# A change to a kernel

A Trainium2 kernel in raw Bass. Each change is traced through the code before it is run; then its result is given, and at the end why.

## The inputs

From the reference program:

~~~python
kernel_name = 'mk_gnn_ffn_d1_gnn_r64_4619fe'
_drawn_inputs = setup_inputs
def setup_inputs(seed: int=0):
    np.random.seed(seed)
    _w = jnp.asarray
    def _rec_inputs():
        import jax
        import jax.numpy as jnp
        _gk = jax.random.key(seed)
        x = -6.415e-05 + 1 * jax.random.normal(jax.random.fold_in(_gk, 1), (10000, 1024), jnp.float32)
        _s = jax.random.randint(jax.random.fold_in(_gk, 2), (1250,), 0, 10000, jnp.int32)
        _d = jax.random.randint(jax.random.fold_in(_gk, 3), (1250,), 0, 10000, jnp.int32)
        _loop = jnp.arange(10000, dtype=jnp.int32)
        src = jnp.concatenate([_s, _d, _loop])
        dst = jnp.concatenate([_d, _s, _loop])
        _o = jnp.argsort(dst, stable=True)
        src = src[_o]
        dst = dst[_o]
        return (x, src, dst)
    x, src, dst = _rec_inputs()
    def _L0_gnn_setup():
        import jax, jax.numpy as jnp
        import numpy as np
        N_NODES = 10000
        N_EDGES = 2500
        DIM = 1024
        key = jax.random.key(seed)
        k1, k2, k3 = jax.random.split(key, 3)
        x = jax.random.normal(k1, (N_NODES, DIM), dtype=jnp.float32)
        edge_index = jax.random.randint(k2, (2, N_EDGES), 0, N_NODES, dtype=jnp.int64)
        W = jax.random.normal(k3, (DIM, DIM), dtype=jnp.float32) * (1.0 / np.sqrt(DIM))
        b = jnp.zeros((DIM,), dtype=jnp.float32)
        return {'x': x, 'edge_index': edge_index, 'W': W, 'b': b}
    _L0_gnn_all = _L0_gnn_setup()
    _L0_gnn_in = {k: v for k, v in _L0_gnn_all.items() if k in ('W', 'b')}
    del _L0_gnn_all
    def _L0_ffn_setup():
        import jax, jax.numpy as jnp
        import numpy as np
        D_MODEL, D_FF, RANK = (1024, 64, 256)
        B, S = (4, 64)
        key = jax.random.key(seed)
        ks = jax.random.split(key, 7)
        return {'x': jax.random.normal(ks[0], (B, S, D_MODEL), dtype=jnp.float32), 'U1': jax.random.normal(ks[1], (D_MODEL, RANK), dtype=jnp.float32) * 0.02, 'V1': jax.random.normal(ks[2], (RANK, D_FF), dtype=jnp.float32) * 0.02, 'b1': jnp.zeros((D_FF,), dtype=jnp.float32), 'U2': jax.random.normal(ks[3], (D_FF, RANK), dtype=jnp.float32) * 0.02, 'V2': jax.random.normal(ks[4], (RANK, D_MODEL), dtype=jnp.float32) * 0.02, 'b2': jnp.zeros((D_MODEL,), dtype=jnp.float32)}
    _L0_ffn_all = _L0_ffn_setup()
    _L0_ffn_in = {k: v for k, v in _L0_ffn_all.items() if k in ('U1', 'V1', 'b1', 'U2', 'V2', 'b2')}
    del _L0_ffn_all
    return {'x': x, 'src': src, 'dst': dst, 'L0_gnn_W': _L0_gnn_in['W'], 'L0_gnn_b': _L0_gnn_in['b'], 'L0_ffn_U1': _L0_ffn_in['U1'], 'L0_ffn_V1': _L0_ffn_in['V1'], 'L0_ffn_b1': _L0_ffn_in['b1'], 'L0_ffn_U2': _L0_ffn_in['U2'], 'L0_ffn_V2': _L0_ffn_in['V2'], 'L0_ffn_b2': _L0_ffn_in['b2']}
def setup_inputs(seed=0):
    import zlib
    import numpy as np
    out = dict(_drawn_inputs(seed))
    spreads = {'L0_gnn_b': (0.0, 0.1), 'L0_ffn_b1': (0.0, 0.8), 'L0_ffn_b2': (0.0, 2.0)}
    factors = {'L0_ffn_U1': 8.0, 'L0_ffn_V1': 8.0, 'L0_ffn_U2': 8.0, 'L0_ffn_V2': 8.0}
    for name, (base, spread) in spreads.items():
        noise = np.random.default_rng([zlib.crc32(name.encode()), seed]).standard_normal(out[name].shape)
        drawn = base * np.exp(spread * noise) if base else spread * noise
        out[name] = jnp.asarray(drawn.astype(out[name].dtype))
    for name, factor in factors.items():
        out[name] = (out[name] * factor).astype(out[name].dtype)
    return out
~~~

## The kernel

This version passes the check below. Parts that the changes do not touch are left out, as marked.

~~~python
from contextlib import ExitStack
import concourse.bass as bass
from concourse import mybir
def gcn_ffn(nc, x, src, dst, W, b, U1, V1, b1, U2, V2, b2, out):
    F32, F32R, F16, I32 = mybir.dt.float32, mybir.dt.float32r, mybir.dt.float16, mybir.dt.int32
    ALU = mybir.AluOpType
    ACT = mybir.ActivationFunctionType
    AX = mybir.AxisListType
    P = 128
    N, D = x.shape
    E = src.shape[0]
    RANK, FF = V1.shape
    EPS = 1e-5
    NT = (N + P - 1) // P
    LAST = N - (NT - 1) * P
    EP = max(p for p in range(1, P + 1) if E % p == 0)
    EC = E // EP
# ... lines 18 to 29 stand in the diff
            return ctx.enter_context(nc.sbuf_tensor(name, shape, dt))
        def sem(name):
            return ctx.enter_context(nc.semaphore(name))
        w_hi = sb("w_hi", [P, KC, D], F32R)
        w_lo = sb("w_lo", [P, KC, D], F32R)
        yt_hi = sb("yt_hi", [P, B, D], F32R)
# ... lines 36 to 70 stand in the diff
        iota_t16 = sb("iota_t16", [P, NT], F16)
        iota_self = sb("iota_self", [P, NT], F16)
# ... lines 73 to 99 stand in the diff
        dinv = sb("dinv", [P, NT], F32)
        dinv_a = sb("dinv_a", [P, NT], F32)
# ... lines 102 to 107 stand in the diff
        ag_st = sb("ag_st", [P, 2, 2, 6], F32)
        ag_mv = sb("ag_mv", [P, 2, 2], F32)
# ... lines 110 to 114 left out
        g_sc = sb("g_sc", [P, B, 1], F32)
        g_bi = sb("g_bi", [P, B, 1], F32)
# ... lines 117 to 121 left out
        f_sc = sb("f_sc", [P, B, 1], F32)
        f_bi = sb("f_bi", [P, B, 1], F32)
# ... lines 124 to 130 stand in the diff
        o_st = sb("o_st", [P, 2, 6], F32)
        o_mv = sb("o_mv", [P, 2], F32)
# ... lines 133 to 139 left out
        ps_a = ctx.enter_context(nc.psum_tensor("ps_a", [P, D], F32))
        ps_z = ctx.enter_context(nc.psum_tensor("ps_z", [P, D], F32))
        ps_t = ctx.enter_context(nc.psum_tensor("ps_t", [P, D], F32))
        ps_q = ctx.enter_context(nc.psum_tensor("ps_q", [P, D], F32))
        dinv_dram = nc.dram_tensor("dinv_dram", [P * NT, 1], F32, kind="Internal").ap()
        src_in, dst_in, u_in, b_in = sem("src_in"), sem("dst_in"), sem("u_in"), sem("b_in")
        w_in = [sem(f"w_in{k}") for k in range(KC)]
        consts = sem("consts")
        prep = sem("prep")
        tiles_ready = sem("tiles_ready")
        mask_ready = sem("mask_ready")
        ident_ready = sem("ident_ready")
        u1T_ps, u1T_sb, u2T_ps, u2T_sb = sem("u1T_ps"), sem("u1T_sb"), sem("u2T_ps"), sem("u2T_sb")
# ... lines 153 to 160 stand in the diff
        over_ready = sem("over_ready")
        tables_ready = sem("tables_ready")
# ... lines 163 to 168 stand in the diff
        out_done = [sem(f"out_done{j}") for j in range(B)]
        idx_ready = sem("idx_ready")
        coef_link, f_link = sem("coef_link"), sem("f_link")
        x_coef, g_coef, f_coef, f_stats = sem("x_coef"), sem("g_coef"), sem("f_coef"), sem("f_stats")
        spread_ready, gn_ready, xs_ready = sem("spread_ready"), sem("gn_ready"), sem("xs_ready")
        nb_sum, y_ready, yT_ps, yT_hi, yT_lo = (sem(n) for n in ("nb_sum", "y_ready", "yT_ps", "yT_hi", "yT_lo"))
        z_ps, z_biased, z_relu, x1_ready, x1n_ready = (sem(n) for n in ("z_ps", "z_biased", "z_relu", "x1_ready", "x1n_ready"))
        xT_ps, xT_ready, h_ps, h_ready, q_ps, out_ready = (sem(n) for n in ("xT_ps", "xT_ready", "h_ps", "h_ready", "q_ps", "out_ready"))
        o_idx, o_in, o_din, o_chain, o_ready, o_used = (sem(n) for n in ("o_idx", "o_in", "o_din", "o_chain", "o_ready", "o_used"))
        block = ctx.enter_context(nc.Block())
        def tile(m, j, shift):
            j += shift
            return m + j // B, j % B
        def number(m, j):
            return m * B + j
# ... lines 184 to 192 left out
        def exists(m, j):
            return not isinstance(m, int) or 0 <= number(m, j) < NT
        def wait(eng, s, value):
            if not isinstance(value, int) or value > 0:
                eng.wait_ge(s, value)
        @block.sync
        def _(sp):
            sp.dma_start(dst_i[0:EP, :], dst.rearrange("(p c) -> p c", p=EP)).then_inc(dst_in, 16)
            sp.dma_start(src_i[0:EP, 0:EC], src.rearrange("(p c) -> p c", p=EP)).then_inc(src_in, 16)
            sp.dma_start(u1_t, U1.rearrange("(k p) r -> p k r", p=P)).then_inc(u_in, 16)
# ... lines 203 to 212 stand in the diff
            def load(m, j):
                rows = LAST if isinstance(m, int) and number(m, j) == NT - 1 else P
                wait(sp, x1_ready, number(m, j) - B + 1)
                sp.dma_start(x_t[0:rows, j, :], x[bass.ds(number(m, j) * P, rows), :]).then_inc(x_in[j], 16)
# ... lines 217 to 231 left out
        def _(pool):
# ... lines 233 to 239 left out
            for table, base in ((iota_t, 0), (iota_t16, 0), (iota_self, int(BIG)), (iota_1, 1), (iota_16, 1)):
                pool.iota(table[:, :], [[1, table.shape[1]]], base=base, channel_multiplier=0,
                          allow_small_or_imprecise_dtypes=True).then_inc(consts, 1)
# ... lines 243 to 257 stand in the diff
            last_row = pool.to_reg(N - 1)
            last_dinv = pool.to_reg(P * NT - 1)
            def stage(m, j):
                t = number(m, j)
                wait(pool, g_in[j], m * 16)
                wait(pool, d_in[j], m * 16)
                pool.tensor_copy(idx_src[:, j:j + 1], nb_src[:, bass.ds(t, 1)]).then_inc(idx_ready, 1)
                pool.tensor_copy(idx_dinv[:, j:j + 1], nb_didx[:, bass.ds(t, 1)]).then_inc(idx_ready, 1)
            def gather(m, j):
# ... lines 267 to 274 left out
                    bounds_check=last_row, oob_is_err=False).then_inc(g_in[j], 16)
                pool.indirect_dma_start(
# ... lines 277 to 282 stand in the diff
                wait(pool, out_done[j], m * 16)
                pool.tensor_tensor(x1_t[:, j, :], z_t, x_t[:, j, :], ALU.add).then_inc(x1_ready, 1)
# ... lines 285 to 303 left out
            def main(over):
# ... lines 305 to 309 left out
                def step(m, j):
# ... lines 311 to 313 left out
                    tm, tj = tile(m, j, 1)
                    if over and exists(tm, tj):
                        general(tm, tj)
# ... lines 317 to 322 stand in the diff
            with pool.If(over > 0):
                main(True)
# ... lines 325 to 327 left out
        def _(act):
            act.wait_ge(u1T_ps, 1)
# ... lines 330 to 353 stand in the diff
                wait(act, y_ready, t)
                act.activation(xs_t, x_t[:, j, :], ACT.Identity, bias=x_bi[:, j, :],
                               scale=x_sc[:, j, :]).then_inc(xs_ready, 1)
            def high_part(m, j):
# ... lines 358 to 371 left out
            def transposed(m, j):
                t = number(m, j)
                act.wait_ge(xT_ps, t + 1)
                wait(act, h_ps, t)
                act.copy(xt_t, ps_t[:, :]).then_inc(xT_ready, 1)
# ... lines 377 to 393 stand in the diff
            n = 0
            def chain(ins):
                nonlocal n
                n += 1
                ins.then_inc(prep, 1)
                dve.wait_ge(prep, n)
# ... lines 400 to 414 left out
            dve.wait_ge(src_in, 16)
            dve.tensor_scalar(tile_i[e, :], dst_i[e, :], 7, None, ALU.arith_shift_right)
# ... lines 417 to 428 stand in the diff
            dve.tensor_copy(didx_e[e, EC:EC + 1], didx_e[e, 0:1])
# ... lines 430 to 467 stand in the diff
            inverse_root(deg[:, :], dinv_a[:, :], dinv_y[:, :], dinv[:, :], chain)
# ... lines 469 to 485 stand in the diff
            chain(dve.tensor_reduce(most_row[:, :], ps_q[0:1, 0:P], AX.X, ALU.max))
            dve.tensor_scalar(over_i[:, :], most_row[:, :], float(SLOTS), None, ALU.is_gt).then_inc(over_ready, 1)
            dve.wait_ge(b_in, 48)
# ... lines 489 to 495 left out
            def coefs(m, j):
# ... lines 497 to 509 left out
                link(dve.tensor_scalar(ag_v[:, :], ag_mv[:, :, 1], EPS, None, ALU.add))
# ... lines 511 to 522 stand in the diff
                wait(dve, x1_ready, t)
                dve.tensor_tensor(z_t, ps_z[:, :], b_all, ALU.add).then_inc(z_biased, 1)
# ... lines 525 to 557 left out
            def general(m, j):
                t = number(m, j)
                with dve.Fori(0, EC) as c:
# ... lines 561 to 575 left out
                    dve.tensor_scalar(o_hot[e, :], iota_1[e, :], low1[e, bass.ds(c, 1)], o_mine[e, :],
# ... lines 577 to 591 stand in the diff
                if over:
                    dve.sem_inc(o_ready, 1)
                steps(dve, step)
            dve.wait_ge(over_ready, 1)
            over = dve.value_load(over_i[0:1, 0:1], min_val=0, max_val=1)
# ... lines 597 to 601 left out
        def _(pe):
            pe.wait_ge(ident_ready, 4)
            pe.wait_ge(u_in, 64)
            for r in range(RC):
                for k in range(KC):
                    mm = pe.transpose((ps_t, ps_q)[r][:, k * P:(k + 1) * P], u1_t[:, k, r * P:(r + 1) * P], ident[:, :])
            mm.then_inc(u1T_ps, 1)
# ... lines 609 to 639 stand in the diff
                    pe.wait_ge(hot_ready, g * 2 + 2)
                    for k in range(GROUP):
                        c = g * GROUP + k
                        pe.matmul(ps_z[:, 0:NT], node_hot[0:EP, r, k, :], in_tile3[0:EP, :, bass.ds(c, 1)],
                                  start=is_at(c, 0), stop=is_at(c, EC - 1))
# ... lines 645 to 674 stand in the diff
                t = number(m, j)
                with pe.Fori(0, EC) as c:
                    pe.wait_ge(o_ready, t * EC + c + 2)
                    for h in range(2):
                        mm = pe.matmul(ps_a[:, h * H2:(h + 1) * H2], o_hot[0:EP, :], on_t[0:EP, h * H2:(h + 1) * H2],
                                       start=False, stop=True, skip_group_check=True)
                    mm.then_inc(o_used, 1)
            def product(m, j, part):
                t = number(m, j)
                if part == 0:
                    pe.wait_ge(yT_lo, t + 1)
                    wait(pe, z_biased, t)
                for k in range(part * KC // 4, (part + 1) * KC // 4):
                    lhs_hi, lhs_lo = yt_hi[:, j, k * P:(k + 1) * P], yt_lo[:, j, k * P:(k + 1) * P]
                    for a, w in ((lhs_hi, w_hi), (lhs_hi, w_lo), (lhs_lo, w_hi)):
                        for h in range(2):
                            mm = pe.matmul(ps_z[:, h * H2:(h + 1) * H2], a, w[:, k, h * H2:(h + 1) * H2],
                                           start=(k == 0 and a is lhs_hi and w is w_hi),
                                           stop=(k == KC - 1 and a is lhs_lo))
                if part == 3:
                    mm.then_inc(z_ps, 1)
# ... lines 696 to 702 stand in the diff
            def turn_x(m, j):
# ... lines 704 to 709 left out
                for k in range(KC):
                    mm = pe.transpose(ps_t[:, k * P:(k + 1) * P], x1n_t[:, k * P:(k + 1) * P], ident[:, :])
                mm.then_inc(xT_ps, 1)
            def ffn_in(m, j):
# ... lines 714 to 733 stand in the diff
                            general(*after)
                    if exists(*now):
                        product(*now, 0)
                    if exists(*after):
# ... lines 738 to 755 stand in the diff
            with pe.If(over > 0):
# ... lines 757 to 775 left out
~~~

## The check

Each version is built for the chip and then run in the instruction-level simulator with its race detector on. The run must end, and the outputs must be finite and agree with the reference within bounds. A version can fail by a data race, a semaphore race, a deadlock, NaN or inf, wrong values, a read of memory that it has not written, or a refusal by the build. The simulator fills memory that was never written with NaN and refuses most reads of bytes that still belong to an earlier tile.

## Change 1, to the kernel above

~~~diff
--- before.py
+++ after.py
@@ -18,12 +18,12 @@
     KC = D // P
     RC = RANK // P
     H2 = D // 2
-    SLOTS = P
+    SLOTS = P // 2
+    WB = 4
     B = 3
     BIG = 1000.0
-    RING = 4
     GROUP = 5
-    assert EC % RING == 0 and EC % (2 * GROUP) == 0 and D == 1024 and FF <= 64 and H2 == 512
+    assert EC % (2 * GROUP) == 0 and EC >= 4 * GROUP and GROUP * NT <= H2 and N <= 7 * 2048 and D == 1024 and FF <= 64 and H2 == 512
     ctx = ExitStack()
     with ctx:
         def sb(name, shape, dt):
@@ -36,35 +36,49 @@
         yt_lo = sb("yt_lo", [P, B, D], F32R)
         in_tile = sb("in_tile", [P, NT * EC], F16)
         in_tile3 = in_tile[:, :].rearrange("p (t c) -> p t c", c=EC)
-        shared = sb("shared", [P, 20 * D], F32)
+        shared = sb("shared", [P, 18 * D], F32)
         x_t = shared[:, 0:3 * D].rearrange("p (b d) -> p b d", b=B)
         z_t = shared[:, 3 * D:4 * D]
-        g_t = shared[:, 4 * D:7 * D].rearrange("p (b d) -> p b d", b=B)
-        x1_t = shared[:, 7 * D:10 * D].rearrange("p (b d) -> p b d", b=B)
-        gn_t = shared[:, 10 * D:11 * D]
-        xs_t = shared[:, 11 * D:12 * D]
-        y_t = shared[:, 12 * D:13 * D]
-        x1n_t = shared[:, 13 * D:14 * D]
-        xt_t = shared[:, 14 * D:15 * D]
-        b_all = shared[:, 15 * D:16 * D]
-        og_t = shared[:, 16 * D:17 * D]
-        on_t = shared[:, 17 * D:18 * D]
+        x1_t = shared[:, 4 * D:7 * D].rearrange("p (b d) -> p b d", b=B)
+        gn_t = shared[:, 7 * D:8 * D]
+        xs_t = shared[:, 8 * D:9 * D]
+        y_t = shared[:, 9 * D:10 * D]
+        x1n_t = shared[:, 10 * D:11 * D]
+        xt_t = shared[:, 11 * D:12 * D]
+        b_all = shared[:, 12 * D:13 * D]
+        og_t = shared[:, 13 * D:14 * D]
+        on_t = shared[:, 14 * D:15 * D]
+        g_t = shared[:, 15 * D:18 * D].rearrange("p (b d) -> p b d", b=B)
         not_first = shared[:, 0:4 * D].bitcast(F16)[0:EP, 0:NT * EC]
-        count = shared[:, 4 * D:12 * D][0:EP, 0:NT * EC]
+        count = shared[:, 4 * D:8 * D].bitcast(F16)[0:EP, 0:NT * EC]
         count3 = count.rearrange("p (t c) -> p t c", c=EC)
-        w_stage = shared[:, 12 * D:20 * D].rearrange("p (k n) -> p k n", k=KC)
-        in_tile32 = shared[:, 12 * D:20 * D][0:EP, 0:NT * EC].rearrange("p (t c) -> p t c", c=EC)
-        u1_t = shared[:, 4 * D:4 * D + KC * RANK].rearrange("p (k r) -> p k r", k=KC)
-        u1T = shared[:, 6 * D:6 * D + RC * D].rearrange("p (r n) -> p r n", r=RC)
-        v2_t = shared[:, 8 * D:8 * D + RC * D].rearrange("p (r n) -> p r n", r=RC)
-        u2_t = shared[:, 10 * D:10 * D + RANK]
-        u2T = shared[:, 10 * D + 256:10 * D + 256 + RC * FF].rearrange("p (r f) -> p r f", r=RC)
-        v1_t = shared[:, 10 * D + 512:10 * D + 512 + RC * FF].rearrange("p (r f) -> p r f", r=RC)
-        assert NT * EC <= 8 * D and 5 * EC <= D and KC * RANK <= 2 * D and RC * FF <= 256 and RANK <= 256
-        uv1 = sb("uv1", [P, KC, FF], F32)
-        uv2 = sb("uv2", [FF + 1, D], F32)
-        b1_t = sb("b1_t", [FF, 1], F32)
-        h_t = sb("h_t", [FF + 1, P], F32)
+        u1T = shared[:, 4 * D:6 * D].rearrange("p (r n) -> p r n", r=RC)
+        v2_t = shared[:, 6 * D:8 * D].rearrange("p (r n) -> p r n", r=RC)
+        w_stage = shared[:, 8 * D:12 * D].rearrange("p (k n) -> p k n", k=WB)
+        hots = shared[:, 8 * D:12 * D].bitcast(F16)
+        node_hot = hots[:, 0:2 * GROUP * P].rearrange("p (b g n) -> p b g n", b=2, g=GROUP)
+        loop_hot = hots[:, 2 * D:2 * D + 2 * GROUP * NT].rearrange("p (b g n) -> p b g n", b=2, g=GROUP)
+        slot_hot = hots[:, 4 * D:4 * D + 2 * GROUP * SLOTS].rearrange("p (b g n) -> p b g n", b=2, g=GROUP)
+        slot_val = hots[:, 5 * D:5 * D + 4 * GROUP * SLOTS].rearrange("p (b g v n) -> p b g v n", b=2, g=GROUP, v=2)
+        u1_t = shared[:, 12 * D:14 * D].rearrange("p (k r) -> p k r", k=KC)
+        u2_t = shared[:, 14 * D:14 * D + RANK]
+        v1_t = shared[:, 14 * D + 256:14 * D + 256 + RC * FF].rearrange("p (r f) -> p r f", r=RC)
+        u2T = shared[:, 14 * D + 512:14 * D + 512 + RC * 2 * FF].rearrange("p (r c f) -> p r c f", r=RC, c=2)
+        b2_t = shared[:, 15 * D:16 * D]
+        edge = [shared[:, 16 * D + i * EC:16 * D + (i + 1) * EC] for i in range(11)]
+        tile_i, low_i, shi_e, dst_i, top_i, digit_i = (a.bitcast(I32) for a in edge[0:6])
+        tile_f, loop_f, tile_lp, digit1, digit2 = edge[6:11]
+        assert NT * EC <= 8 * D and 11 * EC <= 2 * D and KC * RANK <= 2 * D and RC * D <= 2 * D
+        assert RC * FF <= 256 and RANK <= 256 and 4 * GROUP * SLOTS <= 2 * D and 2 * GROUP * P <= 2 * D and FF == 64
+        gn_r = sb("gn_r", [P, D], F32R)
+        uv1 = sb("uv1", [P, KC, 2, FF], F32)
+        uv2_a = sb("uv2_a", [P, D], F32R)
+        uv2_b = sb("uv2_b", [P, D], F32R)
+        b1_t = sb("b1_t", [P, 1], F32)
+        h_t = sb("h_t", [P, P], F32)
+        h_a = sb("h_a", [P, P], F32R)
+        h_b = sb("h_b", [P, P], F32R)
+        tq = sb("tq", [P, NT], F32)
         ident = sb("ident", [P, P], F32)
         below = sb("below", [P, P], F16)
         iota_t = sb("iota_t", [P, NT], F32)
@@ -73,27 +87,16 @@
         iota_1 = sb("iota_1", [P, P], F32)
         iota_16 = sb("iota_16", [P, P], F16)
         src_i = sb("src_i", [P, EC + 1], I32)
-        dst_i = sb("dst_i", [P, EC], I32)
-        tile_i = shared[:, 11 * D + 0 * EC:11 * D + 1 * EC].bitcast(I32)
-        low_i = shared[:, 11 * D + 1 * EC:11 * D + 2 * EC].bitcast(I32)
         didx_e = sb("didx_e", [P, EC + 1], I32)
-        shi_e = shared[:, 11 * D + 2 * EC:11 * D + 3 * EC].bitcast(I32)
-        tile_f = shared[:, 11 * D + 3 * EC:11 * D + 4 * EC]
         low1 = sb("low1", [P, EC], F32)
-        loop_f = shared[:, 11 * D + 4 * EC:11 * D + 5 * EC]
         tile_nb = sb("tile_nb", [P, EC], F32)
-        tile_lp = sb("tile_lp", [P, EC], F32)
-        payload = sb("payload", [P, EC], F32)
         rank1 = sb("rank1", [P, EC], F32)
-        node_hot = sb("node_hot", [P, 2, GROUP, P], F16)
-        loop_hot = sb("loop_hot", [P, 2, GROUP, NT], F16)
-        slot_hot = sb("slot_hot", [P, RING, P], F32)
-        code_i = sb("code_i", [P, NT], I32)
         nb_src = sb("nb_src", [P, NT], I32)
+        nb_from = sb("nb_from", [P, NT], I32)
         nb_lo = sb("nb_lo", [P, NT], I32)
         nb_hi = sb("nb_hi", [P, NT], I32)
         nb_didx = sb("nb_didx", [P, NT], I32)
-        full_f = sb("full_f", [P, NT], F32)
+        empty = sb("empty", [P, NT], F32)
         nb_row = sb("nb_row", [P, NT], F32)
         loops1 = sb("loops1", [P, NT], F32)
         deg = sb("deg", [P, NT], F32)
@@ -102,6 +105,8 @@
         dinv_y = sb("dinv_y", [P, NT], F32)
         dinv2 = sb("dinv2", [P, NT], F32)
         own = sb("own", [P, NT], F32)
+        code_i = sb("code_i", [P, NT], I32)
+        base_t = sb("base_t", [P, NT], F32)
         most = sb("most", [P, 1], F32)
         most_row = sb("most_row", [1, 1], F32)
         over_i = sb("over_i", [1, 1], I32)
@@ -124,7 +129,7 @@
         idx_src = sb("idx_src", [P, B], I32)
         idx_dinv = sb("idx_dinv", [P, B], I32)
         g_dinv = sb("g_dinv", [P, B], F32)
-        spread = in_tile[:, 0:2 * B * P].bitcast(F32).rearrange("p (b n) -> p b n", b=B)
+        spread = sb("spread", [P, B, P], F32R)
         o_src = sb("o_src", [P, 2], I32)
         o_didx = sb("o_didx", [P, 2], I32)
         o_dinv = sb("o_dinv", [P, 1], F32)
@@ -153,8 +158,9 @@
         uv1_ps, uv2_ps, uv_ready = sem("uv1_ps"), sem("uv2_ps"), sem("uv_ready")
         w_hi_ready, w_lo_ready = sem("w_hi_ready"), sem("w_lo_ready")
         count_in, base_ready = sem("count_in"), sem("base_ready")
-        scanned, masked = sem("scanned"), sem("masked")
-        tiles32_ready = sem("tiles32_ready")
+        scanned, digits_ready = sem("scanned"), sem("digits_ready")
+        b2_in, uv2_part, slot_val_ready = sem("b2_in"), sem("uv2_part"), sem("slot_val_ready")
+        tq_ready, digits_ps = sem("tq_ready"), sem("digits_ps")
         hot_ready, hot_used = sem("hot_ready"), sem("hot_used")
         slot_ready, slot_used = sem("slot_ready"), sem("slot_used")
         most_ready, most_ps = sem("most_ready"), sem("most_ps")
@@ -163,6 +169,7 @@
         dinv_out = sem("dinv_out")
         g_zero = sem("g_zero")
         h_one = sem("h_one")
+        gn_hi, gn_lo, h_gelu, h_hi = sem("gn_hi"), sem("gn_lo"), sem("h_gelu"), sem("h_hi")
         x_in = [sem(f"x_in{j}") for j in range(B)]
         g_in = [sem(f"g_in{j}") for j in range(B)]
         d_in = [sem(f"d_in{j}") for j in range(B)]
@@ -203,10 +210,14 @@
             sp.dma_start(u2_t[0:FF, :], U2).then_inc(u_in, 16)
             sp.dma_start(v1_t, V1.rearrange("(r p) f -> p r f", p=P)).then_inc(u_in, 16)
             sp.dma_start(v2_t, V2.rearrange("(r p) n -> p r n", p=P)).then_inc(u_in, 16)
-            sp.dma_start(b1_t[:, :], b1.rearrange("(f o) -> f o", o=1)).then_inc(b_in, 16)
-            sp.dma_start(uv2[FF:FF + 1, :], b2.rearrange("(o n) -> o n", o=1)).then_inc(b_in, 16)
+            for half in range(2):
+                sp.dma_start(b1_t[half * FF:(half + 1) * FF, :], b1.rearrange("(f o) -> f o", o=1)).then_inc(b_in, 16)
+            for row in (64, 96):
+                sp.dma_start(b2_t[row:row + 1, :], b2.rearrange("(o n) -> o n", o=1)).then_inc(b2_in, 16)
             for k in range(KC):
-                sp.dma_start(w_stage[:, k, :], W[k * P:(k + 1) * P, :]).then_inc(w_in[k], 16)
+                if k >= WB:
+                    sp.wait_ge(w_lo_ready, k - WB + 1)
+                sp.dma_start(w_stage[:, k % WB, :], W[k * P:(k + 1) * P, :]).then_inc(w_in[k], 16)
             sp.wait_ge(tables_ready, 1)
             sp.dma_start(dinv_dram.rearrange("(p t) o -> p (t o)", p=P), dinv[:, :]).then_inc(dinv_out, 16)
             sp.dma_start(b_all, b.rearrange("(o n) -> o n", o=1).broadcast_to([P, D])).then_inc(b_in, 16)
@@ -243,15 +254,26 @@
             pool.memset(not_first, 1.0).then_inc(mask_ready, 1)
             pool.wait_ge(mask_ready, 1)
             pool.memset(not_first.rearrange("p (t c) -> p t c", c=EC)[:, :, 0:1], 0.0).then_inc(mask_ready, 1)
-            pool.memset(h_t[:, :], 1.0).then_inc(h_one, 1)
+            pool.memset(h_b[:, :], 1.0).then_inc(h_one, 1)
+            pool.memset(uv2_b[:, :], 0.0).then_inc(h_one, 1)
             for k in range(KC):
                 pool.wait_ge(w_hi_ready, k + 1)
-                pool.tensor_tensor(w_lo[:, k, :], w_stage[:, k, :], w_hi[:, k, :].bitcast(F32),
+                pool.tensor_tensor(w_lo[:, k, :], w_stage[:, k % WB, :], w_hi[:, k, :].bitcast(F32),
                                    ALU.subtract).then_inc(w_lo_ready, 1)
-            pool.wait_ge(scanned, 1)
-            pool.tensor_tensor(count, count, in_tile[0:EP, :], ALU.mult).then_inc(masked, 1)
+            def slot_values(q):
+                for r in range(2):
+                    g = q * 2 + r
+                    wait(pool, slot_used, g - 1)
+                    pool.wait_ge(slot_ready, g + 1)
+                    for v, digit in enumerate((digit1, digit2)):
+                        pool.tensor_tensor(slot_val[0:EP, r, :, v, :], slot_hot[0:EP, r],
+                                           digit[0:EP, bass.ds(g * GROUP, GROUP), None].to_broadcast([EP, GROUP, SLOTS]),
+                                           ALU.mult).then_inc(slot_val_ready, 1)
+            slot_values(0)
+            with pool.Fori(1, EC // (2 * GROUP)) as q:
+                slot_values(q)
             pool.wait_ge(tables_ready, 1)
-            pool.memset(shared[:, 4 * D:7 * D], 0.0).then_inc(g_zero, 1)
+            pool.memset(shared[:, 15 * D:18 * D], 0.0).then_inc(g_zero, 1)
             pool.memset(g_dinv[:, :], 0.0).then_inc(g_zero, 1)
             pool.wait_ge(g_zero, 2)
             pool.wait_ge(dinv_out, 16)
@@ -277,6 +299,13 @@
                     out=g_dinv[:, j:j + 1], out_offset=None, in_=dinv_dram,
                     in_offset=bass.IndirectOffsetOnAxis(ap=idx_dinv[:, j:j + 1], axis=0),
                     bounds_check=last_dinv, oob_is_err=False).then_inc(d_in[j], 16)
+            def low_rows(m, j):
+                t = number(m, j)
+                pool.wait_ge(gn_ready, t + 1)
+                pool.wait_ge(gn_hi, t + 1)
+                half = slice(SLOTS, P)
+                pool.tensor_tensor(gn_r[half, :], gn_t[half, :], gn_r[half, :].bitcast(F32),
+                                   ALU.subtract).then_inc(gn_lo, 1)
             def residual(m, j):
                 t = number(m, j)
                 pool.wait_ge(z_relu, t + 1)
@@ -317,6 +346,9 @@
                     tm, tj = tile(m, j, 4)
                     if exists(tm, tj):
                         gather(tm, tj)
+                    tm, tj = tile(m, j, 2)
+                    if exists(tm, tj):
+                        low_rows(tm, tj)
                 steps(pool, step)
             pool.wait_ge(over_ready, 1)
             over = pool.value_load(over_i[0:1, 0:1], min_val=0, max_val=1)
@@ -330,24 +362,25 @@
             act.copy(u1T[:, 0, :], ps_t[:, :]).then_inc(u1T_sb, 1)
             act.copy(u1T[:, 1, :], ps_q[:, :]).then_inc(u1T_sb, 1)
             act.wait_ge(u2T_ps, 1)
-            act.copy(u2T, ps_z[:, 0:RC * FF].rearrange("p (r f) -> p r f", r=RC)).then_inc(u2T_sb, 1)
+            for c in range(2):
+                act.copy(u2T[:, :, c, :], ps_z[:, 0:RC * FF].rearrange("p (r f) -> p r f", r=RC)).then_inc(u2T_sb, 1)
             for k in range(KC):
                 act.wait_ge(w_in[k], 16)
-                act.copy(w_hi[:, k, :], w_stage[:, k, :]).then_inc(w_hi_ready, 1)
+                act.copy(w_hi[:, k, :], w_stage[:, k % WB, :]).then_inc(w_hi_ready, 1)
             act.wait_ge(uv1_ps, 1)
-            act.copy(uv1[:, :, :], ps_t[:, 0:KC * FF].rearrange("p (k f) -> p k f", k=KC)).then_inc(uv_ready, 1)
+            for c in range(2):
+                act.copy(uv1[:, :, c, :], ps_t[:, 0:KC * FF].rearrange("p (k f) -> p k f", k=KC)).then_inc(uv_ready, 1)
             act.wait_ge(uv2_ps, 1)
-            act.copy(uv2[0:FF, :], ps_q[0:FF, :]).then_inc(uv_ready, 1)
-            act.wait_ge(tiles_ready, 1)
-            act.copy(count, in_tile[0:EP, :]).then_inc(count_in, 1)
-            act.wait_ge(w_lo_ready, KC)
-            act.copy(in_tile32, in_tile3[0:EP]).then_inc(tiles32_ready, 1)
-            def neighbour_rows(m, j):
-                t = number(m, j)
-                act.wait_ge(g_coef, t + 1)
+            act.copy(uv2_a[:, :], ps_q[:, :]).then_inc(uv_ready, 1)
+            act.wait_ge(b2_in, 32)
+            act.wait_ge(h_one, 2)
+            for row in (64, 96):
+                act.copy(uv2_b[row:row + 1, :], b2_t[row:row + 1, :]).then_inc(uv_ready, 1)
+            def high_rows(m, j):
+                t = number(m, j)
+                act.wait_ge(gn_ready, t + 1)
                 wait(act, nb_sum, t)
-                act.activation(gn_t, g_t[:, j, :], ACT.Identity, bias=g_bi[:, j, :],
-                               scale=g_sc[:, j, :]).then_inc(gn_ready, 1)
+                act.copy(gn_r[:, :], gn_t).then_inc(gn_hi, 1)
             def own_rows(m, j):
                 t = number(m, j)
                 act.wait_ge(x_coef, t + 1)
@@ -377,17 +410,22 @@
             def hidden(m, j):
                 t = number(m, j)
                 act.wait_ge(h_ps, t + 1)
+                wait(act, h_ready, t * 2)
+                act.activation(h_t[:, :], ps_t[:, 0:P], ACT.Gelu_apprx_tanh, bias=b1_t[:, :],
+                               scale=1.0).then_inc(h_gelu, 1)
+            def hidden_high(m, j):
+                t = number(m, j)
+                act.wait_ge(h_gelu, t + 1)
                 wait(act, q_ps, t)
-                act.activation(h_t[0:FF, :], ps_t[0:FF, 0:P], ACT.Gelu_apprx_tanh, bias=b1_t[:, :],
-                               scale=1.0).then_inc(h_ready, 1)
+                act.copy(h_a[:, :], h_t[:, :]).then_inc(h_hi, 1)
+                act.copy(h_b[0:FF, :], h_t[0:FF, :]).then_inc(h_ready, 1)
             def step(m, j):
-                for shift, what in ((-1, relu), (1, high_part), (-1, normalise), (-1, transposed),
-                                    (2, neighbour_rows), (2, own_rows), (-1, hidden)):
+                for shift, what in ((-2, hidden), (-2, hidden_high), (1, high_part), (-1, normalise), (2, high_rows),
+                                    (-1, transposed), (2, own_rows), (0, relu)):
                     tm, tj = tile(m, j, shift)
                     if exists(tm, tj):
                         what(tm, tj)
             act.wait_ge(b_in, 48)
-            act.wait_ge(h_one, 1)
             steps(act, step)
         @block.vector
         def _(dve):
@@ -417,12 +455,16 @@
             dve.tensor_scalar(low_i[e, :], dst_i[e, :], P - 1, None, ALU.bitwise_and)
             dve.tensor_scalar(shi_e[e, :], src_i[e, 0:EC], 7, None, ALU.arith_shift_right)
             dve.tensor_scalar(didx_e[e, 0:EC], src_i[e, 0:EC], P - 1, None, ALU.bitwise_and)
+            dve.tensor_scalar(top_i[e, :], src_i[e, 0:EC], 11, None, ALU.arith_shift_right)
+            dve.tensor_scalar(digit_i[e, :], src_i[e, 0:EC], 2047, None, ALU.bitwise_and)
             chain(dve.tensor_tensor(loop_f[e, :], src_i[e, 0:EC], dst_i[e, :], ALU.is_equal))
             dve.tensor_scalar(tile_f[e, :], tile_i[e, :], 0.0, None, ALU.add)
             chain(dve.tensor_scalar(low1[e, :], low_i[e, :], 1.0, None, ALU.add))
             dve.scalar_tensor_tensor(didx_e[e, 0:EC], didx_e[e, 0:EC], float(NT), shi_e[e, :], ALU.mult, ALU.add)
             dve.tensor_copy(src_i[e, EC:EC + 1], src_i[e, 0:1])
-            dve.scalar_tensor_tensor(payload[e, :], src_i[e, 0:EC], float(P), low1[e, :], ALU.mult, ALU.add)
+            dve.tensor_scalar(digit1[e, :], digit_i[e, :], 0.0, None, ALU.add)
+            dve.scalar_tensor_tensor(digit2[e, :], top_i[e, :], 256.0, low1[e, :], ALU.mult,
+                                     ALU.add).then_inc(digits_ready, 1)
             dve.scalar_tensor_tensor(tile_lp[e, :], loop_f[e, :], BIG, tile_f[e, :], ALU.mult,
                                      ALU.add)
             chain(dve.scalar_tensor_tensor(tile_nb[e, :], loop_f[e, :], -BIG, tile_f[e, :], ALU.mult, ALU.add))
@@ -430,38 +472,53 @@
             dve.wait_ge(consts, 5)
             dve.tensor_tensor(in_tile3[e], iota_t[e, :, None].to_broadcast([EP, NT, EC]),
                               tile_nb[e, None, :].to_broadcast([EP, NT, EC]), ALU.is_equal).then_inc(tiles_ready, 1)
+            dve.wait_ge(tiles_ready, 1)
+            dve.wait_ge(uv2_ps, 1)
+            dve.tensor_copy(count, in_tile[e, :]).then_inc(count_in, 1)
+            dve.wait_ge(base_ready, 1)
+            chain(dve.tensor_reduce(base_t[:, :], ps_a[:, 0:NT * GROUP].rearrange("p (t g) -> p t g", g=GROUP), AX.X, ALU.add))
+            dve.tensor_scalar(base_t[:, :], base_t[:, :], 1024.0, None, ALU.min).then_inc(count_in, 1)
+            dve.wait_ge(count_in, 2)
+            chain(dve.tensor_tensor(count3[:, :, 0:1], count3[:, :, 0:1], base_t[e, :, None], ALU.add))
+            dve.wait_ge(mask_ready, 2)
+            dve.tensor_tensor_scan(count, not_first, count, 0.0, ALU.mult, ALU.add).then_inc(scanned, 1)
+            dve.wait_ge(scanned, 1)
+            chain(dve.tensor_tensor(count, count, in_tile[e, :], ALU.mult))
+            left = NT
+            while left > 1:
+                low, left = left // 2, (left + 1) // 2
+                chain(dve.tensor_tensor(count[:, 0:low * EC], count[:, 0:low * EC],
+                                        count[:, left * EC:(left + low) * EC], ALU.add))
+            dve.memset(most[:, :], 0.0)
+            chain(dve.tensor_copy(rank1[e, :], count[:, 0:EC]))
+            dve.tensor_reduce(most[e, :], rank1[e, :], AX.X, ALU.max).then_inc(most_ready, 1)
+            dve.wait_ge(uv_ready, 5)
+            dve.tensor_tensor(uv2_b[0:FF, :], ps_q[0:FF, :], uv2_a[0:FF, :].bitcast(F32),
+                              ALU.subtract).then_inc(uv2_part, 1)
+            dve.tensor_tensor(uv2_b[96:97, :], b2_t[96:97, :], uv2_b[96:97, :].bitcast(F32),
+                              ALU.subtract).then_inc(uv2_part, 1)
+            dve.wait_ge(w_lo_ready, KC)
+            def slot_rows(q):
+                for r in range(2):
+                    g = q * 2 + r
+                    wait(dve, slot_val_ready, g * 2 - 2)
+                    dve.tensor_tensor(slot_hot[e, r], iota_16[e, None, 0:SLOTS].to_broadcast([EP, GROUP, SLOTS]),
+                                      rank1[e, bass.ds(g * GROUP, GROUP), None].to_broadcast([EP, GROUP, SLOTS]),
+                                      ALU.is_equal).then_inc(slot_ready, 1)
             def hot_rows(q):
                 for r in range(2):
                     g = q * 2 + r
                     wait(dve, hot_used, g - 1)
                     for rows, iota, value in ((node_hot, iota_16, low1), (loop_hot, iota_self, tile_lp)):
                         width = iota.shape[1]
-                        dve.tensor_tensor(rows[0:EP, r], iota[0:EP, None, :].to_broadcast([EP, GROUP, width]),
-                                           value[0:EP, bass.ds(g * GROUP, GROUP), None].to_broadcast([EP, GROUP, width]),
-                                           ALU.is_equal).then_inc(hot_ready, 1)
+                        dve.tensor_tensor(rows[e, r], iota[e, None, :].to_broadcast([EP, GROUP, width]),
+                                          value[e, bass.ds(g * GROUP, GROUP), None].to_broadcast([EP, GROUP, width]),
+                                          ALU.is_equal).then_inc(hot_ready, 1)
+            slot_rows(0)
             hot_rows(0)
             with dve.Fori(1, EC // (2 * GROUP)) as q:
+                slot_rows(q)
                 hot_rows(q)
-            dve.wait_ge(base_ready, EC)
-            dve.wait_ge(count_in, 1)
-            chain(dve.tensor_tensor(count3[:, :, 0:1], count3[:, :, 0:1], ps_a[e, 0:NT, None], ALU.add))
-            dve.wait_ge(mask_ready, 2)
-            dve.tensor_tensor_scan(count, not_first, count, 0.0, ALU.mult, ALU.add).then_inc(scanned, 1)
-            dve.wait_ge(masked, 1)
-            chain(dve.tensor_reduce(rank1[e, :], count.rearrange("p (t c) -> p c t", c=EC), AX.X, ALU.add))
-            dve.memset(most[:, :], 0.0).then_inc(prep, 1)
-            n += 1
-            dve.wait_ge(prep, n)
-            dve.tensor_reduce(most[e, :], rank1[e, :], AX.X, ALU.max).then_inc(most_ready, 1)
-            def slot_rows(q):
-                for r in range(RING):
-                    c = q * RING + r
-                    wait(dve, slot_used, c - RING + 1)
-                    dve.tensor_scalar(slot_hot[e, r, :], iota_1[e, :], rank1[e, bass.ds(c, 1)],
-                                      payload[e, bass.ds(c, 1)], ALU.is_equal, ALU.mult).then_inc(slot_ready, 1)
-            slot_rows(0)
-            with dve.Fori(1, EC // RING) as q:
-                slot_rows(q)
             dve.wait_ge(hot_used, EC // GROUP)
             chain(dve.tensor_scalar(loops1[:, :], ps_z[:, H2:H2 + NT], 1.0, None, ALU.add))
             chain(dve.tensor_tensor(deg[:, :], loops1[:, :], ps_z[:, 0:NT], ALU.add))
@@ -469,17 +526,20 @@
             chain(dve.tensor_tensor(dinv2[:, :], dinv[:, :], dinv[:, :], ALU.mult))
             dve.tensor_tensor(own[:, :], dinv2[:, :], loops1[:, :], ALU.mult).then_inc(prep, 1)
             n += 1
-            dve.wait_ge(slot_used, EC)
-            dve.tensor_scalar(code_i[:, :], ps_a[:, H2:H2 + NT], -1.0, None, ALU.add).then_inc(prep, 1)
-            chain(dve.tensor_scalar(full_f[:, :], ps_a[:, H2:H2 + NT], 0.0, None, ALU.is_gt))
-            n += 1
-            dve.wait_ge(prep, n)
-            dve.tensor_scalar(nb_src[:, :], code_i[:, :], 7, None, ALU.arith_shift_right)
-            chain(dve.tensor_scalar(nb_lo[:, :], code_i[:, :], P - 1, None, ALU.bitwise_and))
-            dve.scalar_tensor_tensor(nb_row[:, :], nb_lo[:, :], 1.0, full_f[:, :], ALU.add, ALU.mult)
-            dve.tensor_scalar(nb_hi[:, :], nb_src[:, :], 7, None, ALU.arith_shift_right)
-            chain(dve.tensor_scalar(code_i[:, :], nb_src[:, :], P - 1, None, ALU.bitwise_and))
-            dve.scalar_tensor_tensor(nb_didx[:, :], code_i[:, :], float(NT), nb_hi[:, :], ALU.mult,
+            dve.wait_ge(slot_used, EC // GROUP)
+            dve.tensor_copy(tq[:, :], ps_a[:, H2:H2 + NT]).then_inc(tq_ready, 1)
+            dve.wait_ge(digits_ps, 1)
+            first, second = ps_t[:, 0:NT], ps_t[:, H2:H2 + NT]
+            dve.tensor_scalar(empty[:, :], second, 0.0, float(1 << 20), ALU.is_equal, ALU.mult)
+            chain(dve.tensor_scalar(code_i[:, :], second, 0.0, None, ALU.add))
+            dve.tensor_scalar(nb_hi[:, :], code_i[:, :], 8, None, ALU.arith_shift_right)
+            chain(dve.tensor_scalar(nb_lo[:, :], code_i[:, :], 255, None, ALU.bitwise_and))
+            dve.tensor_scalar(nb_row[:, :], nb_lo[:, :], 0.0, None, ALU.add)
+            chain(dve.scalar_tensor_tensor(nb_from[:, :], nb_hi[:, :], 2048.0, first, ALU.mult, ALU.add))
+            dve.tensor_tensor(nb_src[:, :], nb_from[:, :], empty[:, :], ALU.add)
+            dve.tensor_scalar(nb_hi[:, :], nb_from[:, :], 7, None, ALU.arith_shift_right)
+            chain(dve.tensor_scalar(nb_lo[:, :], nb_from[:, :], P - 1, None, ALU.bitwise_and))
+            dve.scalar_tensor_tensor(nb_didx[:, :], nb_lo[:, :], float(NT), nb_hi[:, :], ALU.mult,
                                      ALU.add).then_inc(tables_ready, 1)
             dve.wait_ge(tables_ready, 1)
             dve.wait_ge(most_ps, 1)
@@ -511,12 +571,22 @@
                 inverse_root(ag_v[:, :], ag_a[:, :], ag_y[:, :], ag_v[:, :], link)
                 dve.wait_ge(d_in[j], m * 16 + 16)
                 dve.tensor_scalar(x_sc[:, j, :], ag_v[:, 0:1], own[:, bass.ds(t, 1)], None, ALU.mult)
-                wait(dve, gn_ready, t - B + 1)
                 link(dve.tensor_scalar(g_sc[:, j, :], ag_v[:, 1:2], g_dinv[:, j:j + 1], None, ALU.mult))
                 dve.scalar_tensor_tensor(x_bi[:, j, :], ag_mv[:, 0, 0:1], -1.0, x_sc[:, j, :], ALU.mult,
                                          ALU.mult).then_inc(x_coef, 1)
                 dve.scalar_tensor_tensor(g_bi[:, j, :], ag_mv[:, 1, 0:1], -1.0, g_sc[:, j, :], ALU.mult,
                                          ALU.mult).then_inc(g_coef, 1)
+            def neighbour_rows(m, j):
+                t = number(m, j)
+                dve.wait_ge(g_coef, t + 1)
+                wait(dve, gn_lo, t)
+                dve.tensor_scalar(gn_t, g_t[:, j, :], g_sc[:, j, :], g_bi[:, j, :], ALU.mult,
+                                  ALU.add).then_inc(gn_ready, 1)
+            def hidden_low(m, j):
+                t = number(m, j)
+                dve.wait_ge(h_hi, t + 1)
+                dve.tensor_tensor(h_a[FF:P, :], h_t[FF:P, :], h_a[FF:P, :].bitcast(F32),
+                                  ALU.subtract).then_inc(h_ready, 1)
             def add_bias(m, j):
                 t = number(m, j)
                 dve.wait_ge(z_ps, t + 1)
@@ -577,15 +647,13 @@
                                       ALU.is_equal, ALU.mult).then_inc(o_ready, 1)
             def main(over):
                 def step(m, j):
-                    tm, tj = tile(m, j, -1)
-                    if exists(tm, tj):
-                        add_bias(tm, tj)
                     tm, tj = tile(m, j, 1)
                     if exists(tm, tj):
                         if over:
                             general(tm, tj)
                         mix(tm, tj, over)
-                    for shift, what in ((-1, ffn_stats), (-2, result), (-1, ffn_coef), (1, low_part), (2, coefs)):
+                    for shift, what in ((-1, ffn_stats), (-2, hidden_low), (-1, ffn_coef), (1, low_part), (2, coefs),
+                                        (2, neighbour_rows), (-2, result), (0, add_bias)):
                         tm, tj = tile(m, j, shift)
                         if exists(tm, tj):
                             what(tm, tj)
@@ -609,31 +677,30 @@
             for r in range(RC):
                 mm = pe.transpose(ps_z[:, r * FF:(r + 1) * FF], u2_t[0:FF, r * P:(r + 1) * P], ident[0:FF, 0:FF])
             mm.then_inc(u2T_ps, 1)
+            pe.wait_ge(tiles_ready, 1)
+            for g in range(EC // GROUP):
+                mm = pe.matmul(ps_a[:, 0:NT * GROUP], below[0:EP, :], in_tile3[0:EP, :, g * GROUP:(g + 1) * GROUP],
+                               start=(g == 0), stop=(g == EC // GROUP - 1))
+            mm.then_inc(base_ready, 1)
             pe.wait_ge(u1T_sb, 2)
             for k in range(KC):
                 for r in range(RC):
                     mm = pe.matmul(ps_t[:, k * FF:(k + 1) * FF], u1T[:, r, k * P:(k + 1) * P], v1_t[:, r, :],
                                    start=(r == 0), stop=(r == RC - 1))
             mm.then_inc(uv1_ps, 1)
-            pe.wait_ge(u2T_sb, 1)
+            pe.wait_ge(u2T_sb, 2)
             for h in range(2):
                 for r in range(RC):
-                    mm = pe.matmul(ps_q[0:FF, h * H2:(h + 1) * H2], u2T[:, r, :], v2_t[:, r, h * H2:(h + 1) * H2],
+                    mm = pe.matmul(ps_q[:, h * H2:(h + 1) * H2], u2T[:, r], v2_t[:, r, h * H2:(h + 1) * H2],
                                    start=(r == 0), stop=(r == RC - 1))
             mm.then_inc(uv2_ps, 1)
-            def over_chunks(chunk, ring):
-                for r in range(ring):
-                    chunk(r, r)
-                with pe.Fori(1, EC // ring - 1) as q:
-                    for r in range(ring):
-                        chunk(q * ring + r, r)
-                for r in range(ring):
-                    chunk(EC - ring + r, r)
+            def turns(turn):
+                turn(0)
+                with pe.Fori(1, EC // (2 * GROUP) - 1) as q:
+                    turn(q)
+                turn(EC // (2 * GROUP) - 1)
             def is_at(c, value):
                 return isinstance(c, int) and c == value
-            def lower_edges(c, r):
-                pe.matmul(ps_a[:, 0:NT], below[0:EP, :], in_tile3[0:EP, :, bass.ds(c, 1)],
-                          start=is_at(c, 0), stop=is_at(c, EC - 1)).then_inc(base_ready, 1)
             def degrees(q):
                 for r in range(2):
                     g = q * 2 + r
@@ -645,30 +712,38 @@
                         mm = pe.matmul(ps_z[:, H2:H2 + NT], node_hot[0:EP, r, k, :], loop_hot[0:EP, r, k, :],
                                        start=is_at(c, 0), stop=is_at(c, EC - 1))
                     mm.then_inc(hot_used, 1)
-            def slots(c, r):
-                pe.wait_ge(slot_ready, c + 1)
-                pe.matmul(ps_a[:, H2:H2 + NT], slot_hot[0:EP, r, :], in_tile32[:, :, bass.ds(c, 1)],
-                          start=is_at(c, 0), stop=is_at(c, EC - 1)).then_inc(slot_used, 1)
-            pe.wait_ge(tiles_ready, 1)
-            over_chunks(lower_edges, RING)
-            degrees(0)
-            with pe.Fori(1, EC // (2 * GROUP) - 1) as q:
+            def slots(q):
+                for r in range(2):
+                    g = q * 2 + r
+                    pe.wait_ge(slot_val_ready, g * 2 + 2)
+                    for k in range(GROUP):
+                        c = g * GROUP + k
+                        mm = pe.matmul(ps_a[:, H2:H2 + NT], slot_val[0:EP, r, k], in_tile3[0:EP, :, bass.ds(c, 1)],
+                                       start=is_at(c, 0), stop=is_at(c, EC - 1))
+                    mm.then_inc(slot_used, 1)
+            def both(q):
                 degrees(q)
-            degrees(EC // (2 * GROUP) - 1)
-            pe.wait_ge(tiles32_ready, 1)
-            over_chunks(slots, RING)
+                slots(q)
+            turns(both)
+            pe.wait_ge(tq_ready, 1)
+            pe.wait_ge(uv_ready, 3)
+            for bank, digit in enumerate((ident[:, 0:SLOTS], ident[:, SLOTS:P])):
+                for half in range(2):
+                    mm = pe.matmul(ps_t[half * SLOTS:(half + 1) * SLOTS, bank * H2:bank * H2 + NT], digit, tq[:, :],
+                                   start=True, stop=True)
+            mm.then_inc(digits_ps, 1)
             pe.wait_ge(most_ready, 1)
-            pe.wait_ge(uv_ready, 2)
+            pe.wait_ge(uv2_part, 2)
             pe.transpose(ps_q[0:1, 0:P], most[:, :], ident[:, :]).then_inc(most_ps, 1)
             pe.wait_ge(w_hi_ready, KC)
             pe.wait_ge(w_lo_ready, KC)
             def neighbours(m, j):
                 t = number(m, j)
-                pe.wait_ge(gn_ready, t + 1)
+                pe.wait_ge(gn_lo, t + 1)
                 pe.wait_ge(spread_ready, t + 1)
                 wait(pe, y_ready, t)
                 for h in range(2):
-                    mm = pe.matmul(ps_a[:, h * H2:(h + 1) * H2], spread[:, j, :], gn_t[:, h * H2:(h + 1) * H2],
+                    mm = pe.matmul(ps_a[:, h * H2:(h + 1) * H2], spread[:, j, :], gn_r[:, h * H2:(h + 1) * H2],
                                    start=True, stop=True)
                 mm.then_inc(nb_sum, 1)
             def general(m, j):
@@ -696,7 +771,7 @@
             def turn_y(m, j):
                 t = number(m, j)
                 pe.wait_ge(y_ready, t + 1)
-                wait(pe, h_ready, t - 2)
+                wait(pe, h_gelu, t - 2)
                 for k in range(KC):
                     mm = pe.transpose(ps_t[:, k * P:(k + 1) * P], y_t[:, k * P:(k + 1) * P], ident[:, :])
                 mm.then_inc(yT_ps, 1)
@@ -714,20 +789,21 @@
                 t = number(m, j)
                 pe.wait_ge(xT_ready, t + 1)
                 for k in range(KC):
-                    mm = pe.matmul(ps_t[0:FF, 0:P], uv1[:, k, :], xt_t[:, k * P:(k + 1) * P],
+                    mm = pe.matmul(ps_t[:, 0:P], uv1[:, k], xt_t[:, k * P:(k + 1) * P],
                                    start=(k == 0), stop=(k == KC - 1))
                 mm.then_inc(h_ps, 1)
             def ffn_out(m, j):
                 t = number(m, j)
-                pe.wait_ge(h_ready, t + 1)
+                pe.wait_ge(h_ready, t * 2 + 2)
                 wait(pe, out_ready, t)
                 for h in range(2):
-                    mm = pe.matmul(ps_q[:, h * H2:(h + 1) * H2], h_t[:, :], uv2[:, h * H2:(h + 1) * H2],
-                                   start=True, stop=True)
+                    cols = slice(h * H2, (h + 1) * H2)
+                    pe.matmul(ps_q[:, cols], h_a[:, :], uv2_a[:, cols], start=True, stop=False)
+                    mm = pe.matmul(ps_q[:, cols], h_b[:, :], uv2_b[:, cols], start=False, stop=True)
                 mm.then_inc(q_ps, 1)
             def main(over):
                 def step(m, j):
-                    now, after, before = (m, j), tile(m, j, 1), tile(m, j, -1)
+                    now, after, before, past = (m, j), tile(m, j, 1), tile(m, j, -1), tile(m, j, -2)
                     if exists(*after):
                         neighbours(*after)
                         if over:
@@ -738,18 +814,16 @@
                         turn_y(*after)
                     if exists(*now):
                         product(*now, 1)
+                    if exists(*past):
+                        ffn_out(*past)
+                    if exists(*now):
+                        product(*now, 2)
                     if exists(*before):
                         turn_x(*before)
                     if exists(*now):
-                        product(*now, 2)
+                        product(*now, 3)
                     if exists(*before):
                         ffn_in(*before)
-                    if exists(*now):
-                        product(*now, 3)
-                    if exists(*before):
-                        ffn_out(*before)
-                if over:
-                    pe.sem_inc(o_used, 1)
                 steps(pe, step)
             pe.wait_ge(over_ready, 1)
             over = pe.value_load(over_i[0:1, 0:1], min_val=0, max_val=1)
~~~

### Trace

1. Hunks in order.
 - Constants: `SLOTS` 128→64, `WB = 4`, `RING` gone, new assert.
 - `shared` 20D→18D, relaid; `count` becomes F16; the hot tables overlay `w_stage`; eleven `edge` rows; new `gn_r`, `uv2_a`, `uv2_b`, `h_a`, `h_b`, `tq`, `nb_from`, `empty`, `base_t`; `spread` gets its own F32R buffer.
 - Semaphores: `digits_ready`, `b2_in`, `uv2_part`, `slot_val_ready`, `tq_ready`, `digits_ps`, `gn_hi`, `gn_lo`, `h_gelu`, `h_hi`.
 - SP: b1 loaded twice, b2 into rows 64 and 96, W staged through four slots.
 - Pool: `uv2_b` zeroing, `slot_values`, `low_rows`.
 - ACT: doubled copies, `high_rows`, split `hidden`, new step order.
 - DVE: digits, rank by scan and tree, interleaved hot rows, new table decode, `neighbour_rows`, `hidden_low`, new order.
 - PE: grouped base, `both`, the digits matmul, two-part `ffn_out`, new order.

2. Sizes. E = 12500, so EP = 125, EC = 100, NT = 79. GROUP·NT = 395 ≤ 512; NT·EC = 7900 ≤ 8192; 11·EC = 1100 ≤ 2048. Space falls by 8 KiB for `shared` and about 7 KiB for the old hot and edge tables. It grows by about 13.5 KiB (`gn_r` 4, uv2 pair net 4, `uv1` 2, `spread` 1.5, `h_a` and `h_b` 1, small tables 1). The net is a decrease.

3. Can W staging deadlock or overwrite? Load k = 4 waits `w_lo_ready` ≥ 1. That is Pool's subtract of slot 0, which itself waited `w_hi_ready` ≥ 1, ACT's read. k = 7 waits 4. ACT reaches its W loop after `u2T_ps`, needing only early PE work. No cycle; both readers are covered.

4. Does `count` (4D:8D) trample `u1T` or `v2_t`? DVE first does `dve.wait_ge(uv2_ps, 1)`, on the last PE reader, and the Trainium skill states that matmuls complete in program order. Covered. The hot tables at 8D:12D follow `dve.wait_ge(w_lo_ready, KC)`. They take F16 ranges 0–1280, 2048–2838, 4096–4736 and 5120–6400, all disjoint.

5. Is the rank right? The base matmuls sum 20 groups in `ps_a[:, 0:395]`; the reduce over g gives the edges in lower partitions. The scan adds the inclusive count. Values are at most about 1024 + 100, exact in F16. Tree: 79 → add 39, left 40; 20; 10; 5; add 2, left 3; add 1, left 2; add 1, left 1. Every slice pair is disjoint and all 79 are folded. `count_in` reaches 2 (copy, min) before the add. The dropped `prep` increment on the `most` memset took its `n += 1` with it, so counts match.

6. Slot pipeline. DVE g waits `slot_val_ready` ≥ 2g−2, Pool's two writes for g−2. Pool g waits `slot_used` ≥ g−1 and `slot_ready` ≥ g+1. PE waits `slot_val_ready` ≥ 2g+2. g = 0, 1: no reuse waits. g = 10: 18, 9, 11, 22. g = 19: 36, 18, 20, 40. Cycle? `slot_rows(q)` needs values of turn q−1, which need PE's slots of q−2, which need `hot_rows(q-2)`, already issued. None. `digits_ready` has no waiter, but Pool reads the digits after `slot_ready`, raised much later on DVE behind several `chain` waits.

7. Decode. digit1 ≤ 2047 and digit2 ≤ 4·256 + 128 = 1152: exact in F16. PE copies rows 0–63 into both halves of `ps_t` bank 0 and rows 64–127 into both halves of bank 1. `uv_ready` ≥ 3 covers ACT's `ps_t` reads. `code & 255` is `low1` (1..128); `code >> 8` is the top. Empty slots get 2^20 added, beyond `last_row`, with `oob_is_err=False`; `nb_row` is 0 there, so the selector is zero if its unseen writer compares with `nb_row`. `g_t` was zeroed, so nothing unwritten is read.

8. FFN algebra. `h_a` holds hi in rows 0–63 and the remainder in 64–127; `uv2_a` repeats uv2's high part. `h_b` rows 0–63 meet uv2's remainder. Row 64 is b2 high and row 96 b2's remainder, with ones in `h_b`; other rows of `uv2_b` are zero. ACT's rows wait `h_one` ≥ 2 and DVE's subtracts wait `uv_ready` = 2 + 1 + 2 = 5. The sum is h·uv2 + b2. `b_in` is 16·2 + 16 = 48, as waited on.

9. Can `h_ready`, raised by ACT and DVE, be met by the wrong pair? `hidden(t)` waits `h_ready` ≥ 2t, so neither engine adds for t until both added for t−1. `h_a` and `h_b` are rewritten only after `q_ps` ≥ t. Closed by those two waits.

10. Neighbour chain. DVE writes `gn_t` after `gn_lo` ≥ t; Pool's `gn_lo` follows `gn_hi`, so both readers are done. ACT rewrites `gn_r` after `nb_sum` ≥ t. PE reads after `gn_lo` ≥ t+1. The dropped `wait(dve, gn_ready, t - B + 1)` guarded `g_sc` against ACT; its reader is now DVE itself, and DVE's wait on `gn_lo` in `neighbour_rows(t-1)`, which Pool raises behind its own `gn_ready` wait, covers that read. `x_sc` remains covered if `mix` waits `xs_ready`, on unseen lines.

11. Loop cycles at step T. PE `neighbours(T+1)` needs `gn_lo` T+2, from step T−1 on Pool, ACT and DVE. ACT's `high_rows(T+1)` there needs `nb_sum` T+1, PE's start of T−1. `turn_y(T+1)` needs `h_gelu` T−1: `hidden(T-2)`, first in ACT's step T, fed by `ffn_in(T-2)` in T−1. `ffn_out(T-2)` needs `hidden_low(T-2)`, which DVE runs before `low_part` and before `result(T-2)`. `add_bias(T)` closes DVE's step and relu(T) ACT's. Next step's `product(T+1,0)` waits `z_biased` T+1. First tile, t = 0: the reuse waits on earlier tiles are ≤ 0 and skipped. Last: shift −2 was already in use for `result`. No cycle shows; Pool's place for `residual` is unseen.

12. The removed `pe.sem_inc(o_used, 1)`: could DVE's general path starve? Its `o_used` wait is unseen. That path runs only if a tile has more than 64 non-loop edges. 2500 edges over 79 tiles average 31.6 with a spread near 5.6; 64 is beyond five spreads. The branch is not entered.

13. Operand rules. Both matmul sides are F32R for `spread`/`gn_r`, `h_a`/`uv2_a` and `h_b`/`uv2_b`. Each DVE subtract has at most one PSUM input, Pool touches only SBUF, and SBUF pairs start in equal quadrants. Whether the builder objects to an F32R memset or an F16 scan output the Trainium skill does not say.

14. No fault stands. The riskiest new access is DVE's F16 `count` over `u1T` and `v2_t`, closed by `dve.wait_ge(uv2_ps, 1)`; next is the shared `h_ready`, closed by `wait(act, h_ready, t * 2)`. The remaining risk lies in unseen lines and builder checks. The forecast is a pass.

Verdict before the run: it passes the check (chance of passing: 75 in 100).

### Result

The version was refused by the build.

~~~text
AssertionError: memset: ap has dtype dt.float32r, which MEMSET cannot write (the compiler back end fails NEFF generation with NCC_IXCG864, an ISA check); memset a float32 bitcast of the access pattern instead, ap.bitcast(dt.float32), which fills it with the constant's float32 bits (a float32r matmul truncates the low 12 mantissa bits of whatever the tile holds)
  line 847, in kernel: gcn_ffn(nc, *args, out)
  line 242, in gcn_ffn: @block.gpsimd
  line 257, in _: pool.memset(h_b[:, :], 1.0).then_inc(h_one, 1)
~~~

## Trying a fix

The message says that a memset cannot write an access pattern of dtype float32r, and it stops at Pool's `pool.memset(h_b[:, :], 1.0)`. Change 1 declares `h_b` and `uv2_b` with `F32R` and fills both by memset; before it, the same place filled the F32 tile `h_t`. Step 13 raised this question and left it open. The next line, `pool.memset(uv2_b[:, :], 0.0)`, makes the same slip, but the build stopped before reaching it. A repair can write the same constants through a float32 view while the tiles stay F32R for the matmuls. Bitcasting the two memset operands does that. Redeclaring the tiles as F32 would disturb the matmul pairs and the rounding writes. The other printed Pool memsets have F32 or F16 targets.

~~~diff
--- before.py
+++ after.py
@@ -255,6 +255,6 @@
             pool.wait_ge(mask_ready, 1)
             pool.memset(not_first.rearrange("p (t c) -> p t c", c=EC)[:, :, 0:1], 0.0).then_inc(mask_ready, 1)
-            pool.memset(h_b[:, :], 1.0).then_inc(h_one, 1)
-            pool.memset(uv2_b[:, :], 0.0).then_inc(h_one, 1)
+            pool.memset(h_b[:, :].bitcast(F32), 1.0).then_inc(h_one, 1)
+            pool.memset(uv2_b[:, :].bitcast(F32), 0.0).then_inc(h_one, 1)
             for k in range(KC):
                 pool.wait_ge(w_hi_ready, k + 1)
~~~

Both memsets now write float32, and 1.0 and 0.0 have zero low mantissa bits, so truncation by a float32r matmul changes neither. Bytes, space and the `h_one` count of 2 stay the same. The remaining risk is a fault hidden by the early refusal: another builder check, such as on the three-dimensional stationary operands or the F16 scan, or a race in the new pipeline. The trace found none, so a pass is more likely than not. Chance of passing: 70 in 100.

The patched version failed with a data race.

~~~text
RaceCondition: Serialization hazard (Pool instruction with Q7 core 4 reading SBUF partitions 64-79 then Pool instruction with Q7 core 0 reading SBUF partitions 64-79): the earlier instruction is Pool instruction #80 and engine Pool is only synchronized with Pool instructions through #76 when the current instruction issues; two Q7 cores both reading, or both writing, the same 16 SBUF partitions at the same time can corrupt data and hang the Pool engine (seen on trn2 hardware). Make the Pool engine wait for the earlier instruction's completion before it issues the current one.
Earlier instruction:
I-1456 :  PL TensorCopy out=[dt.int32@idx_dinv_set:[[3, 128], [1, 1]]] in=[dt.int32@nb_didx_set+3:[[79, 128], [1, 1]]]  update:S[idx_ready]++1
Current instruction:
[cut]
~~~

### A second try, on top of the first

The first fault is gone: the build accepts both memsets, and a race that the refusal hid now shows. Pool instruction #80 copies into `idx_dinv` from `nb_didx` over 128 partitions, so Q7 core 4 reads partitions 64-79. The current instruction is cut; the only printed Pool compute that starts at partition 64 is change 1's `low_rows`, whose cores count from `half = slice(SLOTS, P)`, so core 0 reads 64-79. Its waits on `gn_ready` and `gn_hi` do not cover #80; Pool is synchronized only through #76. A repair can separate this subtract from its full-height Pool neighbours on both sides. A wait ahead of it needs counts that rest on the left-out step order. Issuing it from DVE, as `hidden_low` already is, removes the shifted Pool operand altogether.

~~~diff
--- before.py
+++ after.py
@@ -300,11 +300,4 @@
                     in_offset=bass.IndirectOffsetOnAxis(ap=idx_dinv[:, j:j + 1], axis=0),
                     bounds_check=last_dinv, oob_is_err=False).then_inc(d_in[j], 16)
-            def low_rows(m, j):
-                t = number(m, j)
-                pool.wait_ge(gn_ready, t + 1)
-                pool.wait_ge(gn_hi, t + 1)
-                half = slice(SLOTS, P)
-                pool.tensor_tensor(gn_r[half, :], gn_t[half, :], gn_r[half, :].bitcast(F32),
-                                   ALU.subtract).then_inc(gn_lo, 1)
             def residual(m, j):
                 t = number(m, j)
@@ -347,7 +340,4 @@
                     if exists(tm, tj):
                         gather(tm, tj)
-                    tm, tj = tile(m, j, 2)
-                    if exists(tm, tj):
-                        low_rows(tm, tj)
                 steps(pool, step)
             pool.wait_ge(over_ready, 1)
@@ -583,4 +573,11 @@
                 dve.tensor_scalar(gn_t, g_t[:, j, :], g_sc[:, j, :], g_bi[:, j, :], ALU.mult,
                                   ALU.add).then_inc(gn_ready, 1)
+            def low_rows(m, j):
+                t = number(m, j)
+                dve.wait_ge(gn_ready, t + 1)
+                dve.wait_ge(gn_hi, t + 1)
+                half = slice(SLOTS, P)
+                dve.tensor_tensor(gn_r[half, :], gn_t[half, :], gn_r[half, :].bitcast(F32),
+                                  ALU.subtract).then_inc(gn_lo, 1)
             def hidden_low(m, j):
                 t = number(m, j)
@@ -654,5 +651,5 @@
                         mix(tm, tj, over)
                     for shift, what in ((-1, ffn_stats), (-2, hidden_low), (-1, ffn_coef), (1, low_part), (2, coefs),
-                                        (2, neighbour_rows), (-2, result), (0, add_bias)):
+                                        (2, neighbour_rows), (-2, result), (2, low_rows), (0, add_bias)):
                         tm, tj = tile(m, j, shift)
                         if exists(tm, tj):
~~~

No printed Pool compute then starts above partition 0. `gn_lo` keeps one increment per tile, and `neighbour_rows` and PE keep their waits. In step T, `low_rows(T+2)` needs `high_rows(T+2)`, which needs `gn_ready` from earlier in the same DVE step and `nb_sum` from `neighbours(T+1)`; neither needs `add_bias(T)`, so no cycle shows. The risk is a left-out wait that relied on Pool's place, or another hidden fault in the FFN or decode. Chance of passing: 72 in 100.

The patched version passed the check.

The run confirms the bitcast memsets and the subtract on DVE: it ended with no race, no deadlock and outputs within bounds. It was not run on a chip. The patch cures both faults and keeps the high-and-low split. It gives up Pool's share of that work: DVE now does the subtract itself and waits for ACT's `gn_hi` before it reaches `add_bias`. Part of the Pool step order and some of DVE's function bodies are left out of the print, so the absence of a deadlock rests on the run as well as on the printed waits. The over-64 branch remains unproven.

## Why change 1 failed

The first fault is one of dtype. MEMSET cannot write float32r; the rule comes from the build's message. Before the change the fill went to `h_t`, an F32 tile, so the same form was legal. The bitcast fills the same bytes with float32 bits, which have zero mantissa bits for both constants, so truncation loses nothing.

The second fault is one of Pool order. The Trainium skill (GPSIMD Engine Reference) states that each Q7 core starts its share of the next Pool instruction as soon as its own share is done, so consecutive Pool instructions are no barrier between cores. The cores are counted from the operand's start partition, so a 128-row copy and a subtract that starts at row 64 give the same 16 partitions to different cores, and that hazard is real on trn2. Before the change no printed Pool compute started above partition 0, so each core met its own rows in order. With the subtract on DVE that holds again. The message's current instruction is cut, so its name comes from the core and partitions that the message gives, from the printed lines and from the run that passes once the subtract leaves Pool.

On a chip. The build refuses this version, so no program exists and nothing reaches a chip.

The trace in hindsight. Step 13 reached the first deciding place, raised the F32R memset as an open question and did not settle it. Step 14 then counted it as no fault, named "builder checks" only as a remaining risk and put the F16 `count` overlay first as the riskiest access.

The printed code gave the warning. `h_b` and `uv2_b` are declared F32R, and no other printed memset targets an F32R buffer. The printed F32R writes come from ACT copies or tensor-tensor subtracts, which are different instructions and no evidence for MEMSET. Step 8 used the fills for their values, without their dtype.

The second fault lay in `low_rows`. Step 10 checked it against ACT, DVE and PE, and step 13 checked memory and quadrants for Pool. Neither compared `half = slice(SLOTS, P)` with the full-height copies that Pool issues in `stage`, so Pool against Pool was never traced.

The refusal came before any run, so the ordering arguments of steps 3 to 11 were not run for this version. The passing run of the patched version bears on those that the patch left as they were.

To carry over. When a change retargets a memset to a newly declared float32r buffer, check the dtype of the memset's access pattern by itself: MEMSET cannot write float32r, and copies or subtracts into such buffers do not show that it can. When a Pool compute instruction starts at another partition than its Pool neighbours, work out which Q7 core serves each group of 16 partitions. Where different cores would touch the same group, check for a completion wait between the two instructions, before and after the shifted one.
